# Eight-chunk DLRM tower: final-layer output moved to a pick PSUM bank, two Gram units issued early, prologue and tail reordered, last pair reads split between two DMA queues

A Trainium2 kernel in raw Bass, reviewed for correctness before it was run.

## The reference

~~~python
import numpy as np
import jax
import jax.numpy as jnp
def _softmax(x, axis=-1):
    return jax.nn.softmax(x, axis=axis)
def _gelu(x):
    return jax.nn.gelu(x, approximate=True)
def _silu(x):
    return jax.nn.silu(x)
def _sigmoid(x):
    return jax.nn.sigmoid(x)
def _layernorm(x, axis=-1, eps=1e-05):
    m = jnp.mean(x, axis=axis, keepdims=True)
    v = jnp.var(x, axis=axis, keepdims=True)
    return (x - m) / jnp.sqrt(v + eps)
def _scatter_add(tgt, idx, src, axis=0):
    return tgt.at[idx].add(src)
def _segment_sum(src, seg, n):
    return jax.ops.segment_sum(src, seg, n)
kernel_name = 'mk_dlrm_tower_d1_rec_r8_cf1030'
def setup_inputs(seed: int=0):
    np.random.seed(seed)
    _w = jnp.asarray
    def _rec_inputs():
        import jax
        import jax.numpy as jnp
        _tk = jax.random.key(seed)
        ids = jnp.stack([jax.random.randint(jax.random.fold_in(_tk, 200 + f), (2048,), 0, v, jnp.int32) for f, v in enumerate([125000, 1000, 1250, 12500, 1000, 1250, 12500, 1250, 1250, 1250, 1250, 1250, 12500, 12500, 1000, 1250, 1250, 1250, 12500, 1250, 12500, 1000, 1000, 1250, 12500, 12500])], axis=1)
        tbl_0 = 0.05 * jax.random.normal(jax.random.fold_in(_tk, 500 + 0), (125000, 128), jnp.float32)
        tbl_1 = 0.05 * jax.random.normal(jax.random.fold_in(_tk, 500 + 1), (1000, 128), jnp.float32)
        tbl_2 = 0.05 * jax.random.normal(jax.random.fold_in(_tk, 500 + 2), (1250, 128), jnp.float32)
        tbl_3 = 0.05 * jax.random.normal(jax.random.fold_in(_tk, 500 + 3), (12500, 128), jnp.float32)
        tbl_4 = 0.05 * jax.random.normal(jax.random.fold_in(_tk, 500 + 4), (1000, 128), jnp.float32)
        tbl_5 = 0.05 * jax.random.normal(jax.random.fold_in(_tk, 500 + 5), (1250, 128), jnp.float32)
        tbl_6 = 0.05 * jax.random.normal(jax.random.fold_in(_tk, 500 + 6), (12500, 128), jnp.float32)
        tbl_7 = 0.05 * jax.random.normal(jax.random.fold_in(_tk, 500 + 7), (1250, 128), jnp.float32)
        tbl_8 = 0.05 * jax.random.normal(jax.random.fold_in(_tk, 500 + 8), (1250, 128), jnp.float32)
        tbl_9 = 0.05 * jax.random.normal(jax.random.fold_in(_tk, 500 + 9), (1250, 128), jnp.float32)
        tbl_10 = 0.05 * jax.random.normal(jax.random.fold_in(_tk, 500 + 10), (1250, 128), jnp.float32)
        tbl_11 = 0.05 * jax.random.normal(jax.random.fold_in(_tk, 500 + 11), (1250, 128), jnp.float32)
        tbl_12 = 0.05 * jax.random.normal(jax.random.fold_in(_tk, 500 + 12), (12500, 128), jnp.float32)
        tbl_13 = 0.05 * jax.random.normal(jax.random.fold_in(_tk, 500 + 13), (12500, 128), jnp.float32)
        tbl_14 = 0.05 * jax.random.normal(jax.random.fold_in(_tk, 500 + 14), (1000, 128), jnp.float32)
        tbl_15 = 0.05 * jax.random.normal(jax.random.fold_in(_tk, 500 + 15), (1250, 128), jnp.float32)
        tbl_16 = 0.05 * jax.random.normal(jax.random.fold_in(_tk, 500 + 16), (1250, 128), jnp.float32)
        tbl_17 = 0.05 * jax.random.normal(jax.random.fold_in(_tk, 500 + 17), (1250, 128), jnp.float32)
        tbl_18 = 0.05 * jax.random.normal(jax.random.fold_in(_tk, 500 + 18), (12500, 128), jnp.float32)
        tbl_19 = 0.05 * jax.random.normal(jax.random.fold_in(_tk, 500 + 19), (1250, 128), jnp.float32)
        tbl_20 = 0.05 * jax.random.normal(jax.random.fold_in(_tk, 500 + 20), (12500, 128), jnp.float32)
        tbl_21 = 0.05 * jax.random.normal(jax.random.fold_in(_tk, 500 + 21), (1000, 128), jnp.float32)
        tbl_22 = 0.05 * jax.random.normal(jax.random.fold_in(_tk, 500 + 22), (1000, 128), jnp.float32)
        tbl_23 = 0.05 * jax.random.normal(jax.random.fold_in(_tk, 500 + 23), (1250, 128), jnp.float32)
        tbl_24 = 0.05 * jax.random.normal(jax.random.fold_in(_tk, 500 + 24), (12500, 128), jnp.float32)
        tbl_25 = 0.05 * jax.random.normal(jax.random.fold_in(_tk, 500 + 25), (12500, 128), jnp.float32)
        _rk = jax.random.fold_in(_tk, 7)
        r_dense_output = -0.000520686 + 1.00062 * jax.random.normal(jax.random.fold_in(_rk, 101), (2048, 128), jnp.float32)
        W_top1 = 0.0405887 * jax.random.normal(jax.random.fold_in(_tk, 801), (607, 512), jnp.float32)
        W_top2 = 0.0441942 * jax.random.normal(jax.random.fold_in(_tk, 802), (512, 256), jnp.float32)
        W_top3 = 0.0625 * jax.random.normal(jax.random.fold_in(_tk, 803), (256, 1), jnp.float32)
        b_top1 = jnp.zeros((512,), jnp.float32)
        b_top2 = jnp.zeros((256,), jnp.float32)
        return (r_dense_output, ids, tbl_0, tbl_1, tbl_2, tbl_3, tbl_4, tbl_5, tbl_6, tbl_7, tbl_8, tbl_9, tbl_10, tbl_11, tbl_12, tbl_13, tbl_14, tbl_15, tbl_16, tbl_17, tbl_18, tbl_19, tbl_20, tbl_21, tbl_22, tbl_23, tbl_24, tbl_25, W_top1, b_top1, W_top2, b_top2, W_top3)
    r_dense_output, ids, tbl_0, tbl_1, tbl_2, tbl_3, tbl_4, tbl_5, tbl_6, tbl_7, tbl_8, tbl_9, tbl_10, tbl_11, tbl_12, tbl_13, tbl_14, tbl_15, tbl_16, tbl_17, tbl_18, tbl_19, tbl_20, tbl_21, tbl_22, tbl_23, tbl_24, tbl_25, W_top1, b_top1, W_top2, b_top2, W_top3 = _rec_inputs()
    def _L0_rec_setup():
        import jax, jax.numpy as jnp
        import numpy as np
        B, NUM_SPARSE, D = (2048, 26, 128)
        key = jax.random.key(seed)
        k1, k2 = jax.random.split(key)
        dense_output = jax.random.normal(k1, (B, D), dtype=jnp.float32)
        embeddings = jax.random.normal(k2, (B, NUM_SPARSE, D), dtype=jnp.float32)
        return {'dense_output': dense_output, 'embeddings': embeddings}
    _L0_rec_all = _L0_rec_setup()
    _L0_rec_in = {k: v for k, v in _L0_rec_all.items() if k in ()}
    del _L0_rec_all
    return {'r_dense_output': r_dense_output, 'ids': ids, 'tbl_0': tbl_0, 'tbl_1': tbl_1, 'tbl_2': tbl_2, 'tbl_3': tbl_3, 'tbl_4': tbl_4, 'tbl_5': tbl_5, 'tbl_6': tbl_6, 'tbl_7': tbl_7, 'tbl_8': tbl_8, 'tbl_9': tbl_9, 'tbl_10': tbl_10, 'tbl_11': tbl_11, 'tbl_12': tbl_12, 'tbl_13': tbl_13, 'tbl_14': tbl_14, 'tbl_15': tbl_15, 'tbl_16': tbl_16, 'tbl_17': tbl_17, 'tbl_18': tbl_18, 'tbl_19': tbl_19, 'tbl_20': tbl_20, 'tbl_21': tbl_21, 'tbl_22': tbl_22, 'tbl_23': tbl_23, 'tbl_24': tbl_24, 'tbl_25': tbl_25, 'W_top1': W_top1, 'b_top1': b_top1, 'W_top2': W_top2, 'b_top2': b_top2, 'W_top3': W_top3}
def reference(r_dense_output, ids, tbl_0, tbl_1, tbl_2, tbl_3, tbl_4, tbl_5, tbl_6, tbl_7, tbl_8, tbl_9, tbl_10, tbl_11, tbl_12, tbl_13, tbl_14, tbl_15, tbl_16, tbl_17, tbl_18, tbl_19, tbl_20, tbl_21, tbl_22, tbl_23, tbl_24, tbl_25, W_top1, b_top1, W_top2, b_top2, W_top3):
    import jax
    import jax.numpy as jnp
    def _L0_rec_ref(dense_output, embeddings):
        import jax, jax.numpy as jnp
        import numpy as np
        B, NUM_SPARSE, D = (2048, 26, 128)
        combined = jnp.concatenate([dense_output[:, None, :], embeddings], axis=1)
        interactions = jnp.einsum('bfd,bgd->bfg', combined, combined)
        F = combined.shape[1]
        iu, ju = jnp.triu_indices(F, k=1)
        interactions_flat = interactions[:, iu, ju]
        return jnp.concatenate([dense_output, interactions_flat], axis=1)
    e = jnp.stack([tbl_0[ids[:, 0]], tbl_1[ids[:, 1]], tbl_2[ids[:, 2]], tbl_3[ids[:, 3]], tbl_4[ids[:, 4]], tbl_5[ids[:, 5]], tbl_6[ids[:, 6]], tbl_7[ids[:, 7]], tbl_8[ids[:, 8]], tbl_9[ids[:, 9]], tbl_10[ids[:, 10]], tbl_11[ids[:, 11]], tbl_12[ids[:, 12]], tbl_13[ids[:, 13]], tbl_14[ids[:, 14]], tbl_15[ids[:, 15]], tbl_16[ids[:, 16]], tbl_17[ids[:, 17]], tbl_18[ids[:, 18]], tbl_19[ids[:, 19]], tbl_20[ids[:, 20]], tbl_21[ids[:, 21]], tbl_22[ids[:, 22]], tbl_23[ids[:, 23]], tbl_24[ids[:, 24]], tbl_25[ids[:, 25]]], axis=1)
    z = _L0_rec_ref(r_dense_output, e)
    z = z.reshape(z.shape[0], -1)
    h = jnp.concatenate([z, r_dense_output], axis=1)
    h = jnp.maximum(h @ W_top1 + b_top1, 0.0)
    h = jnp.maximum(h @ W_top2 + b_top2, 0.0)
    y = h @ W_top3
    return y
_drawn_inputs = setup_inputs
def setup_inputs(seed=0):
    import zlib
    import numpy as np
    out = dict(_drawn_inputs(seed))
    spreads = {'b_top1': (0.0, 0.1), 'b_top2': (0.0, 0.1)}
    factors = {}
    for name, (base, spread) in spreads.items():
        noise = np.random.default_rng([zlib.crc32(name.encode()), seed]).standard_normal(out[name].shape)
        drawn = base * np.exp(spread * noise) if base else spread * noise
        out[name] = jnp.asarray(drawn.astype(out[name].dtype))
    for name, factor in factors.items():
        out[name] = (out[name] * factor).astype(out[name].dtype)
    return out
~~~

## The kernel before

This version passed the check below.

~~~python
from contextlib import ExitStack
import numpy as np
import concourse.bass as bass
from concourse import mybir
F32 = mybir.dt.float32
F32R = mybir.dt.float32r
I32 = mybir.dt.int32
ALU = mybir.AluOpType
ACT = mybir.ActivationFunctionType
P = 128
BATCH = 2048
D = 128
VOCAB = [125000, 1000, 1250, 12500, 1000, 1250, 12500, 1250, 1250, 1250, 1250, 1250, 12500,
         12500, 1000, 1250, 1250, 1250, 12500, 1250, 12500, 1000, 1000, 1250, 12500, 12500]
TABLES = len(VOCAB)
F = TABLES + 1
H1, H2 = 512, 256
PICKED = sorted(range(TABLES), key=lambda f: VOCAB[f])[:7]
GATHERED = [f for f in range(TABLES) if f not in PICKED]
RP = 125
BLOCKS = [VOCAB[f] // RP for f in PICKED]
MAX_BLOCKS = max(BLOCKS)
ORDER = GATHERED + PICKED
TURNED = 1 + len(GATHERED)
TILE = 128
CHUNK = 256
TILES = CHUNK // TILE
CHUNKS = BATCH // CHUNK
QUAD = 4
QUADS = TURNED // QUAD
GROUP = 4
GF = GROUP * F
GROUPS = TILE // GROUP
UNIT = 4
UNITS = GROUPS // UNIT
GRAM_BANKS = 3
LENT = max(u for u in range(UNITS) if u % GRAM_BANKS == 2)
BANK = 512
NPICK = len(PICKED)
PAIRS_PICKED = -(-NPICK // 2)
STAGED = 4
HOTS = 3
HALF = F // 2
OFFSETS = [(c, 0, F - 1) for c in range(1, HALF + 1)] + [(HALF + 1, 0, HALF)]
PAIRS = sum(n for _, _, n in OFFSETS)
KP = 117
KSTEPS = PAIRS // KP
assert QUADS == 5 and H2 == 2 * P and UNITS > 2 * KSTEPS
assert TURNED % QUAD == 0 and GROUPS % UNIT == 0 and UNITS % GRAM_BANKS == 2 and PAIRS_PICKED % 2 == 0
assert NPICK == STAGED + 3
assert PAIRS == KP * KSTEPS and all(VOCAB[f] % RP == 0 for f in PICKED)
def pair_runs():
    out, row = [], 0
    for c, f, n in OFFSETS:
        while n:
            take = min(n, KP - row % KP)
            out.append(((F + 1) * f + c, take, row // KP, row % KP))
            f, n, row = f + take, n - take, row + take
    return out
def pair_rows():
    index = {}
    for r in range(F):
        for s in range(r + 1, F):
            index[(r, s)] = D + len(index)
    feature = [0] + [f + 1 for f in ORDER]
    rows = []
    for q, n, _, _ in pair_runs():
        for j in range(n):
            r, s = divmod(q + (F + 1) * j, F)
            rows.append(index[tuple(sorted((feature[r], feature[s])))])
    return rows
def build(nc, dense, ids, ids_t, tables, w_pairs, w_dense, b1, w2, b2, w3, y_out):
    with ExitStack() as ctx:
        def sb(name, shape, dt=F32):
            return ctx.enter_context(nc.sbuf_tensor(name, shape, dt))
        def psum(name, shape):
            return ctx.enter_context(nc.psum_tensor(name, shape, F32))
        def sem(name):
            return ctx.enter_context(nc.semaphore(name))
        gram_dram = nc.dram_tensor("gram_scratch", (TILES, GROUP, F, F, GROUPS), F32, kind="Internal").ap()
        ident = sb("ident", [P, P])
        ids_sb = [sb(f"ids{t}", [P, TABLES], I32) for t in range(TILES)]
        rows_sb = [sb(f"rows{t}", [P, TURNED, D]) for t in range(TILES)]
        feat_sb = [sb(f"feat{t}", [P, GROUPS, GROUP, F]) for t in range(TILES)]
        gram_sb = [sb(f"gram{t}", [P, GF, GROUPS]) for t in range(TILES)]
        table_sb = [sb(f"table{i}", [RP, 2, BLOCKS[i], D], F32R) for i in range(NPICK)]
        picks_sb = sb("picks", [RP, NPICK, CHUNK], I32)
        row_id = {n: sb(f"row_id{n}", [P, n], I32) for n in sorted(set(BLOCKS))}
        hot_sb = [sb(f"hot{i}", [RP, max(BLOCKS[i::HOTS]), CHUNK], F32R) for i in range(HOTS)]
        pairs_raw = sb("pairs_raw", [KP, KSTEPS, CHUNK])
        pairs_sb = sb("pairs", [KP, 2, KSTEPS, CHUNK], F32R)
        dense_sb = sb("dense_t", [P, CHUNK])
        h1_sb = sb("h1", [P, H1 // P, CHUNK])
        h2_sb = sb("h2", [P, H2 // P, CHUNK])
        y_sb = sb("y", [P, BATCH // TILE])
        y_rows = sb("y_rows", [BATCH // TILE, TILE])
        w_pairs_sb = sb("w_pairs_sb", [KP, 2, KSTEPS, H1], F32R)
        w_pairs_stage = gram_sb[1].rearrange("p q n -> p (q n)")[
            0:KP, MAX_BLOCKS * D:MAX_BLOCKS * D + KSTEPS * H1].rearrange("p (k n) -> p k n", k=KSTEPS)
        w_dense_stage = h1_sb.rearrange("p k n -> p (k n)").rearrange("p (k n) -> p k n", k=2)
        w_pairs_last = rows_sb[0].rearrange("p f d -> p (f d)")[0:KP, 0:KSTEPS * H1].rearrange(
            "p (k n) -> p k n", k=KSTEPS)
        w_dsum_sb = sb("w_dsum_sb", [P, H1])
        w2_sb = sb("w2_sb", [P, H1 // P, H2])
        w3_sb = sb("w3_sb", [P, H2 // P])
        b1_sb = sb("b1_sb", [P, H1 // P])
        b2_sb = sb("b2_sb", [P, H2 // P])
        turn_ps = [psum(f"turn{i}", [P, QUAD, TILE]) for i in range(2)]
        pick_ps = [psum(f"pickps{i}", [P, 2, CHUNK]) for i in range(2)]
        gram_ps = [psum(f"gramps{i}", [P, BANK]) for i in range(2)] + [pick_ps[0].rearrange("p i n -> p (i n)")]
        top_ps = [psum(f"top{i}", [P, BANK]) for i in range(2)]
        weights_in = sem("weights_in")
        ident_zero = sem("ident_zero")
        ident_ready = sem("ident_ready")
        staged = [sem(f"staged{i}") for i in range(STAGED)]
        split_high = sem("split_high")
        split_low = sem("split_low")
        ids_in = [sem(f"ids_in{t}") for t in range(TILES)]
        picks_in = sem("picks_in")
        dense_in = [sem(f"dense_in{t}") for t in range(TILES)]
        gathered = [[sem(f"gathered{t}_{q}") for q in range(QUADS)] for t in range(TILES)]
        turned = sem("turned")
        feat_act = sem("feat_act")
        feat_dve = sem("feat_dve")
        hot_made = sem("hot_made")
        picked = sem("picked")
        pick_out = sem("pick_out")
        gram_made = sem("gram_made")
        gram_out = sem("gram_out")
        scratch_in = [sem(f"scratch_in{t}") for t in range(TILES)]
        pairs_in = sem("pairs_in")
        pairs_last = sem("pairs_last")
        pairs_high = sem("pairs_high")
        pairs_low = sem("pairs_low")
        w_high = sem("w_high")
        w_low = sem("w_low")
        w_last_in = sem("w_last_in")
        dense_copied = sem("dense_copied")
        top1_made = sem("top1_made")
        h1_ready = sem("h1_ready")
        top2_made = sem("top2_made")
        h2_ready = sem("h2_ready")
        top3_made = sem("top3_made")
        top_free = sem("top_free")
        y_turned = sem("y_turned")
        y_ready = sem("y_ready")
        y_written = sem("y_written")
        NB1, NB2 = H1 // P, H2 // P
        WEIGHTS = 6
        ACT_QUADS, DVE_QUADS = (QUADS + 1) // 2, QUADS // 2
        runs = pair_runs()
        CALL_A, CALL_B = CHUNKS - 1, CHUNKS
        def columns(call):
            if isinstance(call, int) and call >= CALL_A:
                return slice(TILE * (call - CALL_A), TILE * (call - CALL_A + 1)), TILE
            return slice(0, CHUNK), CHUNK
        def slots_of(q):
            return [f for f in range(QUAD * q, QUAD * q + QUAD) if f > 0]
        def started(c):
            return not isinstance(c, int) or c > 0
        def feat_out(t, q):
            return feat_sb[t][:, :, :, QUAD * q:QUAD * q + QUAD].rearrange("p n s f -> p f s n")
        def feat_in(q):
            return turn_ps[q % 2][:].rearrange("p f (s n) -> p f s n", s=GROUP)
        def last_user(i):
            return max(k for k in range(NPICK) if k % HOTS == i % HOTS)
        def stage(i, n):
            flat = gram_sb[i % STAGED // 2].rearrange("p q n -> p (q n)")
            at = i % 2 * MAX_BLOCKS * D
            return flat[0:RP, at:at + n * D].rearrange("p (j d) -> p j d", d=D)
        block = ctx.enter_context(nc.Block())
        @block.sync
        def _(sp):
            def load_ids(t, c):
                sp.dma_start(ids_sb[t][:], ids[bass.ds(c * CHUNK + t * TILE, TILE), :]).then_inc(ids_in[t], 16)
            def load_dense(t, c):
                sp.dma_start(rows_sb[t][:, 0, :],
                             dense[bass.ds(c * CHUNK + t * TILE, TILE), :]).then_inc(dense_in[t], 16)
            def load_picks(c):
                sp.dma_start(picks_sb[:], ids_t[:, bass.ds(c * CHUNK, CHUNK)].unsqueeze(0)
                             .to_broadcast([RP, NPICK, CHUNK])).then_inc(picks_in, 16)
            def load_table(i):
                sp.dma_start(stage(i, BLOCKS[i]), tables[PICKED[i]].rearrange("(p j) d -> p j d", p=RP)
                             ).then_inc(staged[i % STAGED], 16)
            def next_tile(t, c):
                landed = sp.to_reg(16 * QUAD * c) if started(c - 1) else 16 * QUAD
                landed0 = sp.to_reg(16 * (QUAD - 1) * c) if started(c - 1) else 16 * (QUAD - 1)
                sp.wait_ge(ids_in[t], 16)
                for q in range(1, QUADS):
                    sp.wait_ge(gathered[t][q], landed)
                sp.wait_ge(gathered[t][0], landed0)
                load_ids(t, c)
                freed = QUADS * (TILES * (c - 1) + t) + 1
                if started(c - 1):
                    freed = sp.to_reg(freed)
                sp.wait_ge(dense_in[t], 16)
                sp.wait_ge(turned, freed)
                load_dense(t, c)
            def next_picks(c):
                made = NPICK * c if isinstance(c, int) else sp.to_reg(NPICK * c)
                sp.wait_ge(picks_in, 16)
                sp.wait_ge(hot_made, made)
                load_picks(c)
            def write_gram(t, c):
                sp.wait_ge(gram_out, UNITS * (TILES * c + t + 1))
                for s in range(GROUP):
                    sp.dma_start(gram_dram[t, s].rearrange("f g n -> f (g n)"),
                                 gram_sb[t][F * s:F * s + F, F * s:F * s + F, :]
                                 .rearrange("p g n -> p (g n)")).then_inc(scratch_in[t], 16)
            def read_pairs(c):
                for t in range(TILES):
                    sp.wait_ge(scratch_in[t], 16 * GROUP)
                    sp.wait_ge(scratch_in[t], 16 * GROUP * (c + 1))
                if started(c):
                    split = KSTEPS * c if isinstance(c, int) else sp.to_reg(KSTEPS * c)
                    sp.wait_ge(pairs_low, split)
                flat = gram_dram.rearrange("t s f g n -> (f g) (t s) n")
                for q, n, k, row in runs:
                    sp.dma_start(pairs_raw[row:row + n, k, :].rearrange("p (u n) -> p u n", n=GROUPS),
                                 flat[q:q + (F + 1) * (n - 1) + 1:F + 1]).then_inc(pairs_in, 16)
            def chunk(c, last):
                read = 16 * len(runs) * c if isinstance(c, int) else sp.to_reg(16 * len(runs) * c)
                if not last:
                    next_tile(0, c + 1)
                    next_picks(c + 1)
                sp.wait_ge(scratch_in[0], 16)
                sp.wait_ge(pairs_in, read)
                write_gram(0, c)
                if not last:
                    next_tile(1, c + 1)
                    write_gram(1, c)
                    read_pairs(c)
            def read_tile_pairs(t, done):
                sp.wait_ge(pairs_low, KSTEPS * (CHUNKS - 1))
                sp.wait_ge(scratch_in[t], 16 * GROUP * CHUNKS)
                flat = gram_dram[t].rearrange("s f g n -> (f g) s n")
                for q, n, k, row in runs:
                    sp.dma_start(pairs_raw[row:row + n, k, TILE * t:TILE * t + TILE]
                                 .rearrange("p (s n) -> p s n", n=GROUPS),
                                 flat[q:q + (F + 1) * (n - 1) + 1:F + 1]).then_inc(done, 16)
            load_ids(0, 0)
            load_picks(0)
            load_table(0)
            load_table(1)
            load_ids(1, 0)
            load_table(2)
            load_table(3)
            load_dense(0, 0)
            for i in range(STAGED, NPICK):
                sp.wait_ge(split_low, i - STAGED + 1)
                load_table(i)
            load_dense(1, 0)
            sp.wait_ge(split_low, STAGED)
            sp.dma_start(w_pairs_stage, w_pairs.rearrange("(k p) n -> p k n", p=KP)).then_inc(weights_in, 16)
            sp.dma_start(w_dense_stage, w_dense.rearrange("(k p) n -> p k n", p=P)).then_inc(weights_in, 16)
            sp.dma_start(w2_sb[:], w2.rearrange("(k p) n -> p k n", p=P)).then_inc(weights_in, 16)
            sp.dma_start(w3_sb[:], w3).then_inc(weights_in, 16)
            sp.dma_start(b1_sb[:], b1).then_inc(weights_in, 16)
            sp.dma_start(b2_sb[:], b2).then_inc(weights_in, 16)
            next_picks(1)
            next_tile(0, 1)
            write_gram(0, 0)
            next_tile(1, 1)
            write_gram(1, 0)
            read_pairs(0)
            with sp.Fori(1, CHUNKS - 1) as c:
                chunk(c, False)
            chunk(CHUNKS - 1, True)
            sp.wait_ge(turned, QUADS * (TILES * (CHUNKS - 1) + 1))
            sp.dma_start(w_pairs_last, w_pairs.rearrange("(k p) n -> p k n", p=KP)).then_inc(w_last_in, 16)
            read_tile_pairs(0, pairs_in)
            write_gram(1, CHUNKS - 1)
            read_tile_pairs(1, pairs_last)
            sp.wait_ge(y_ready, 1)
            sp.dma_start(y_out, y_rows[:]).then_inc(y_written, 16)
            sp.wait_ge(y_written, 16)
        @block.gpsimd
        def _(pool):
            def chunk(c):
                for t in range(TILES):
                    pool.wait_ge(ids_in[t], 16 * (c + 1))
                    for q in range(QUADS):
                        if started(c):
                            freed = pool.to_reg(QUADS * (TILES * (c - 1) + t) + q + 1)
                            pool.wait_ge(ids_in[t], 16)
                            pool.wait_ge(turned, freed)
                        for f in slots_of(q):
                            table = ORDER[f - 1]
                            nc.gpsimd.indirect_dma_start(
                                out=rows_sb[t][:, f, :], out_offset=None, in_=tables[table][:, :],
                                in_offset=bass.IndirectOffsetOnAxis(ap=ids_sb[t][:, table:table + 1], axis=0),
                            ).then_inc(gathered[t][q], 16)
            for n in row_id:
                nc.gpsimd.iota(row_id[n][:], pattern=[[1, n]], base=0, channel_multiplier=n).then_inc(ident_ready, 1)
            nc.gpsimd.memset(ident[:], 0.0).then_inc(ident_zero, 1)
            pool.wait_ge(ident_zero, 1)
            nc.gpsimd.affine_select(out=ident[:], in_=ident[:], compare_op=ALU.not_equal, fill=1.0, base=0,
                                    pattern=[[-1, P]], channel_multiplier=1).then_inc(ident_ready, 1)
            chunk(0)
            with pool.Fori(1, CHUNKS) as c:
                chunk(c)
        @block.tensor
        def _(pe):
            def transposes(t, c, q):
                tile = TILES * c + t
                if q == 0:
                    pe.wait_ge(dense_in[t], 16 * (c + 1))
                pe.wait_ge(gathered[t][q], 16 * len(slots_of(q)) * (c + 1))
                before = (ACT_QUADS if q % 2 == 0 else DVE_QUADS) * tile + q // 2
                if not isinstance(before, int) or before > 0:
                    pe.wait_ge(feat_act if q % 2 == 0 else feat_dve, before)
                for j in range(QUAD):
                    last = nc.tensor.transpose(turn_ps[q % 2][:, j, :], rows_sb[t][:, QUAD * q + j, :], ident[:])
                last.then_inc(turned, 1)
            def pick(i, c):
                pe.wait_ge(hot_made, NPICK * c + i + 1)
                if not started(c):
                    pe.wait_ge(split_low, i + 1)
                before = PAIRS_PICKED * c + i // 2 - 1
                if i % 2 == 0 and (started(c) or before > 0):
                    pe.wait_ge(pick_out, before)
                if i == 0 and started(c):
                    pe.wait_ge(gram_out, UNITS * (TILES * c - 1) + LENT + 1)
                for j in range(BLOCKS[i]):
                    for half in range(2):
                        last = nc.tensor.matmul(pick_ps[i // 2 % 2][:, i % 2, :], table_sb[i][:, half, j, :],
                                                hot_sb[i % HOTS][:, j, :], start=(j == 0 and half == 0),
                                                stop=(j == BLOCKS[i] - 1 and half == 1))
                last.then_inc(picked, 1)
            def gram(t, c, u):
                tile = TILES * c + t
                if u == 0:
                    pe.wait_ge(feat_act, ACT_QUADS * (tile + 1))
                    pe.wait_ge(feat_dve, DVE_QUADS * (tile + 1))
                    pe.wait_ge(pick_out, PAIRS_PICKED * (c + 1))
                before = UNITS * tile + (u - GRAM_BANKS + 1 if u >= GRAM_BANKS else u - 1)
                if u >= GRAM_BANKS or (u < 2 and (not isinstance(before, int) or before > 0)):
                    pe.wait_ge(gram_out, before)
                for j in range(UNIT):
                    x = feat_sb[t][:, UNIT * u + j].rearrange("p s f -> p (s f)")
                    last = nc.tensor.matmul(gram_ps[u % GRAM_BANKS][0:GF, GF * j:GF * j + GF], x, x, start=True, stop=True)
                last.then_inc(gram_made, 1)
            def layer1(call, m):
                cols, n = columns(call)
                tail = n < CHUNK
                if m == 0:
                    if not tail:
                        pe.wait_ge(pairs_low, KSTEPS * (call + 1))
                    elif call == CALL_A:
                        pe.wait_ge(w_last_in, 16)
                        pe.wait_ge(pairs_in, 16 * len(runs) * CHUNKS)
                    else:
                        pe.wait_ge(pairs_last, 16 * len(runs))
                    if not tail or call == CALL_A:
                        pe.wait_ge(dense_copied, TILES * (call + 1))
                    pe.wait_ge(top_free, call + 1)
                if m >= 2:
                    pe.wait_ge(h1_ready, NB1 * call + m - 1)
                ps = top_ps[m % 2][:, 0:n]
                for k in range(KSTEPS):
                    if tail:
                        nc.tensor.matmul(ps, w_pairs_last[:, k, P * m:P * m + P], pairs_raw[:, k, cols],
                                         start=(k == 0), stop=False)
                        continue
                    for w_half, x_half in ((0, 0), (0, 1), (1, 0)):
                        nc.tensor.matmul(ps, w_pairs_sb[:, w_half, k, P * m:P * m + P],
                                         pairs_sb[:, x_half, k, :],
                                         start=(k == 0 and w_half == x_half), stop=False)
                nc.tensor.matmul(ps, w_dsum_sb[:, P * m:P * m + P], dense_sb[:, cols],
                                 start=False, stop=True).then_inc(top1_made, 1)
            def layer2(call, m):
                cols, n = columns(call)
                ps = top_ps[m % 2][:, 0:n]
                for k in range(NB1):
                    if m == 0:
                        pe.wait_ge(h1_ready, NB1 * call + max(k, 2) + 1)
                    elif k == 0:
                        pe.wait_ge(h1_ready, NB1 * (call + 1))
                    last = nc.tensor.matmul(ps, w2_sb[:, k, P * m:P * m + P], h1_sb[:, k, cols],
                                            start=(k == 0), stop=(k == NB1 - 1))
                last.then_inc(top2_made, 1)
            def layer3(call):
                cols, n = columns(call)
                pe.wait_ge(h2_ready, NB2 * (call + 1))
                for t in range(n // TILE):
                    at = cols.start + TILE * t
                    for k in range(NB2):
                        last = nc.tensor.matmul(top_ps[0][:, t:t + 1], h2_sb[:, k, at:at + TILE],
                                                w3_sb[:, k:k + 1], start=(k == 0), stop=(k == NB2 - 1))
                last.then_inc(top3_made, 1)
            def gram_b_and_picks(c):
                for u in range(UNITS):
                    gram(1, c - 1, u)
                for i in range(NPICK):
                    pick(i, c)
                    if i > 0 and i <= QUADS:
                        transposes(0, c, i - 1)
            pe.wait_ge(ident_ready, 1 + len(row_id))
            for i in range(NPICK):
                pick(i, 0)
            for q in range(QUADS):
                transposes(0, 0, q)
            for u in range(UNITS):
                gram(0, 0, u)
            for q in range(QUADS):
                transposes(1, 0, q)
            pe.wait_ge(weights_in, 16 * WEIGHTS)
            with pe.Fori(1, CHUNKS - 1) as c:
                gram_b_and_picks(c)
                transposes(1, c, 0)
                transposes(1, c, 1)
                for u in range(UNITS):
                    gram(0, c, u)
                for m in range(NB1):
                    layer1(c - 1, m)
                transposes(1, c, 2)
                layer2(c - 1, 0)
                layer2(c - 1, 1)
                transposes(1, c, 3)
                transposes(1, c, 4)
                layer3(c - 1)
            c = CHUNKS - 1
            gram_b_and_picks(c)
            for u in range(UNITS):
                gram(0, c, u)
            for m in range(NB1):
                layer1(c - 1, m)
            for q in range(QUADS):
                transposes(1, c, q)
            for u in range(UNITS):
                gram(1, c, u)
            layer2(c - 1, 0)
            layer2(c - 1, 1)
            layer3(c - 1)
            for call in (CALL_A, CALL_B):
                for m in range(NB1):
                    layer1(call, m)
                layer2(call, 0)
                layer2(call, 1)
                layer3(call)
            pe.wait_ge(top_free, 1 + CHUNKS + 1)
            nc.tensor.transpose(top_ps[1][0:BATCH // TILE, 0:TILE], y_sb[:], ident[:]).then_inc(y_turned, 1)
        @block.scalar
        def _(act):
            def copy_quad(t, c, q):
                tile = TILES * c + t
                if q == 0 and started(c):
                    act.wait_ge(dense_copied, TILES * (c - 1) + t + 1)
                act.wait_ge(turned, QUADS * tile + q + 1)
                nc.scalar.copy(feat_out(t, q), feat_in(q)).then_inc(feat_act, 1)
            def copy_picked(k, c):
                n = min(2, NPICK - 2 * k)
                act.wait_ge(picked, NPICK * c + min(2 * k + 2, NPICK))
                for t in range(TILES):
                    at = TURNED + 2 * k
                    last = nc.scalar.copy(
                        feat_sb[t][:, :, :, at:at + n].rearrange("p n s f -> p f s n"),
                        pick_ps[k % 2][:, 0:n, TILE * t:TILE * t + TILE].rearrange("p f (s n) -> p f s n", s=GROUP))
                last.then_inc(pick_out, 1)
            def copy_gram(t, c, u):
                if u == 0 and started(c):
                    act.wait_ge(scratch_in[t], 16 * GROUP * c)
                if u == 0 and not started(c):
                    act.wait_ge(split_low, NPICK)
                    if t == 1:
                        act.wait_ge(w_low, 1)
                act.wait_ge(gram_made, UNITS * (TILES * c + t) + u + 1)
                nc.scalar.copy(gram_sb[t][0:GF, :, UNIT * u:UNIT * u + UNIT].rearrange("p q n -> p n q"),
                               gram_ps[u % GRAM_BANKS][0:GF, 0:UNIT * GF].rearrange("p (n q) -> p n q", q=GF)
                               ).then_inc(gram_out, 1)
            def layer1(call, m):
                cols, n = columns(call)
                act.wait_ge(top1_made, NB1 * call + m + 1)
                nc.scalar.activation(h1_sb[:, m, cols], top_ps[m % 2][:, 0:n], ACT.Relu,
                                     bias=b1_sb[:, m:m + 1]).then_inc(h1_ready, 1)
            def split_pairs(c, k):
                if k == 0:
                    act.wait_ge(pairs_in, 16 * len(runs) * (c + 1))
                nc.scalar.copy(pairs_sb[:, 0, k, :], pairs_raw[:, k, :]).then_inc(pairs_high, 1)
            def gram_a_and_split(c):
                for u in range(UNITS):
                    copy_gram(0, c, u)
                    if u % 2 == 0 and u > 0:
                        split_pairs(c - 1, u // 2 - 1)
            def gram_b_and_picks(c):
                for u in range(UNITS):
                    copy_gram(1, c - 1, u)
                for i in range(NPICK):
                    if i % 2 == 1 or i == NPICK - 1:
                        copy_picked(i // 2, c)
                    if i > 0 and i <= QUADS and i % 2 == 1:
                        copy_quad(0, c, i - 1)
            for i in range(NPICK):
                act.wait_ge(staged[i % STAGED], 16 * (i // STAGED + 1))
                nc.scalar.copy(table_sb[i][:, 0], stage(i, BLOCKS[i])).then_inc(split_high, 1)
            for k in range(PAIRS_PICKED):
                copy_picked(k, 0)
            act.wait_ge(weights_in, 16 * WEIGHTS)
            nc.scalar.copy(w_pairs_sb[:, 0], w_pairs_stage).then_inc(w_high, 1)
            for q in range(0, QUADS, 2):
                copy_quad(0, 0, q)
            for u in range(UNITS):
                copy_gram(0, 0, u)
            for q in range(0, QUADS, 2):
                copy_quad(1, 0, q)
            with act.Fori(1, CHUNKS - 1) as c:
                gram_b_and_picks(c)
                copy_quad(1, c, 0)
                gram_a_and_split(c)
                for m in range(NB1):
                    layer1(c - 1, m)
                copy_quad(1, c, 2)
                copy_quad(1, c, 4)
            c = CHUNKS - 1
            gram_b_and_picks(c)
            gram_a_and_split(c)
            for m in range(NB1):
                layer1(c - 1, m)
            for q in range(0, QUADS, 2):
                copy_quad(1, c, q)
            for u in range(UNITS):
                copy_gram(1, c, u)
            for call in (CALL_A, CALL_B):
                for m in range(NB1):
                    layer1(call, m)
        @block.vector
        def _(dve):
            def one_hot(i, c):
                if i == 0:
                    dve.wait_ge(picks_in, 16 * (c + 1))
                before = NPICK * (c - 1) + last_user(i) + 1 if i < HOTS else NPICK * c + i - HOTS + 1
                if started(c) or i >= HOTS:
                    dve.wait_ge(picked, before)
                for j in range(BLOCKS[i]):
                    last = nc.vector.tensor_scalar(hot_sb[i % HOTS][:, j, :], picks_sb[:, i, :],
                                                   row_id[BLOCKS[i]][0:RP, j:j + 1], None, ALU.is_equal)
                last.then_inc(hot_made, 1)
            def copy_quad(t, c, q):
                dve.wait_ge(turned, QUADS * (TILES * c + t) + q + 1)
                nc.vector.tensor_copy(feat_out(t, q), feat_in(q)).then_inc(feat_dve, 1)
            def dense_copies(c):
                dve.wait_ge(feat_act, ACT_QUADS * (TILES * c + 1) + 1)
                for t in range(TILES):
                    nc.vector.tensor_copy(
                        dense_sb[:, TILE * t:TILE * t + TILE].rearrange("p (s n) -> p s n", s=GROUP),
                        feat_sb[t][:, :, :, 0].rearrange("p n s -> p s n")).then_inc(dense_copied, 1)
            def layer2(call, m):
                cols, n = columns(call)
                dve.wait_ge(top2_made, NB2 * call + m + 1)
                nc.vector.tensor_scalar(h2_sb[:, m, cols], top_ps[m % 2][:, 0:n], b2_sb[:, m:m + 1], 0.0,
                                        ALU.add, ALU.max).then_inc(h2_ready, 1)
            def layer3(call):
                cols, n = columns(call)
                at = (CHUNKS - 1) * TILES + cols.start // TILE if n < CHUNK else call * TILES
                dve.wait_ge(top3_made, call + 1)
                nc.vector.tensor_copy(y_sb[:, bass.ds(at, n // TILE)],
                                      top_ps[0][:, 0:n // TILE]).then_inc(top_free, 1)
            def split_pairs(c):
                for k in range(KSTEPS):
                    dve.wait_ge(pairs_high, KSTEPS * c + k + 1)
                    nc.vector.tensor_tensor(pairs_sb[:, 1, k, :], pairs_raw[:, k, :], pairs_sb[:, 0, k, :],
                                            ALU.subtract).then_inc(pairs_low, 1)
            def picks(c):
                for i in range(HOTS, NPICK):
                    one_hot(i, c)
                    if i % 2 == 0:
                        copy_quad(0, c, i - HOTS)
            dve.wait_ge(ident_ready, 1 + len(row_id))
            for i in range(NPICK):
                dve.wait_ge(split_high, i + 1)
                nc.vector.tensor_tensor(table_sb[i][:, 1], stage(i, BLOCKS[i]), table_sb[i][:, 0],
                                        ALU.subtract).then_inc(split_low, 1)
                one_hot(i, 0)
            dve.wait_ge(weights_in, 16 * WEIGHTS)
            nc.vector.tensor_tensor(w_dsum_sb[:], w_dense_stage[:, 0, :], w_dense_stage[:, 1, :],
                                    ALU.add).then_inc(top_free, 1)
            dve.wait_ge(w_high, 1)
            nc.vector.tensor_tensor(w_pairs_sb[:, 1], w_pairs_stage, w_pairs_sb[:, 0],
                                    ALU.subtract).then_inc(w_low, 1)
            for q in range(1, QUADS, 2):
                copy_quad(0, 0, q)
            for i in range(HOTS):
                one_hot(i, 1)
            for q in range(1, QUADS, 2):
                copy_quad(1, 0, q)
            dense_copies(0)
            with dve.Fori(1, CHUNKS - 1) as c:
                picks(c)
                copy_quad(1, c, 1)
                split_pairs(c - 1)
                layer2(c - 1, 0)
                layer2(c - 1, 1)
                copy_quad(1, c, 3)
                layer3(c - 1)
                dense_copies(c)
                for i in range(HOTS):
                    one_hot(i, c + 1)
            c = CHUNKS - 1
            picks(c)
            split_pairs(c - 1)
            copy_quad(1, c, 1)
            copy_quad(1, c, 3)
            dense_copies(c)
            for call in (c - 1, CALL_A, CALL_B):
                layer2(call, 0)
                layer2(call, 1)
                layer3(call)
            dve.wait_ge(y_turned, 1)
            nc.vector.tensor_copy(y_rows[:], top_ps[1][0:BATCH // TILE, 0:TILE]).then_inc(y_ready, 1)
def kernel(**inputs):
    import concourse.bacc as bacc
    from concourse.bass_utils import run_bass_kernel_spmd
    def column_blocks(a):
        return np.ascontiguousarray(np.asarray(a).reshape(-1, P).T)
    w1 = np.asarray(inputs["W_top1"])
    ids = np.ascontiguousarray(inputs["ids"])
    arrays = {
        "dense": np.ascontiguousarray(inputs["r_dense_output"]),
        "ids": ids,
        "ids_t": np.ascontiguousarray(ids.T[PICKED]),
        "w_pairs": np.ascontiguousarray(w1[np.array(pair_rows())]),
        "w_dense": np.concatenate([w1[:D], w1[D + PAIRS:]]),
        "b1": column_blocks(inputs["b_top1"]),
        "w2": np.ascontiguousarray(inputs["W_top2"]),
        "b2": column_blocks(inputs["b_top2"]),
        "w3": column_blocks(inputs["W_top3"]),
    }
    for f in range(TABLES):
        arrays[f"tbl_{f}"] = np.ascontiguousarray(inputs[f"tbl_{f}"])
    nc = bacc.Bacc("TRN2", target_bir_lowering=False, num_devices=1)
    ap = {n: nc.dram_tensor(n, a.shape, mybir.dt.from_np(a.dtype), kind="ExternalInput").ap()
          for n, a in arrays.items()}
    y = nc.dram_tensor("y_out", (BATCH // TILE, TILE), F32, kind="ExternalOutput").ap()
    build(nc, ap["dense"], ap["ids"], ap["ids_t"], [ap[f"tbl_{f}"] for f in range(TABLES)], ap["w_pairs"],
          ap["w_dense"], ap["b1"], ap["w2"], ap["b2"], ap["w3"], y)
    result = run_bass_kernel_spmd(nc, [arrays], core_ids=[0])
    return result.results[0]["y_out"].reshape(BATCH, 1)
~~~

## The change

The change shortens the stretches where engines wait on each other. The final layer's result goes to the second pick bank, so the two `top_ps` banks are released as soon as layer 2 has been read. The first two Gram units of the second tile run before layer 3, and the prologue interleaves picks with transposes as the loop does. In the tail, layer 3 is delayed behind the next layer-1 block, and five of the last fifteen pair reads are issued from GpSimd.

~~~diff
--- before.py
+++ after.py
@@ -33,20 +33,22 @@
 GROUPS = TILE // GROUP
 UNIT = 4
 UNITS = GROUPS // UNIT
 GRAM_BANKS = 3
+EARLY = 2
 LENT = max(u for u in range(UNITS) if u % GRAM_BANKS == 2)
 BANK = 512
 NPICK = len(PICKED)
+POOL_RUNS = 5
 PAIRS_PICKED = -(-NPICK // 2)
 STAGED = 4
 HOTS = 3
 HALF = F // 2
 OFFSETS = [(c, 0, F - 1) for c in range(1, HALF + 1)] + [(HALF + 1, 0, HALF)]
 PAIRS = sum(n for _, _, n in OFFSETS)
 KP = 117
 KSTEPS = PAIRS // KP
-assert QUADS == 5 and H2 == 2 * P and UNITS > 2 * KSTEPS
+assert QUADS == 5 and H2 == 2 * P and UNITS >= 2 * KSTEPS
 assert TURNED % QUAD == 0 and GROUPS % UNIT == 0 and UNITS % GRAM_BANKS == 2 and PAIRS_PICKED % 2 == 0
 assert NPICK == STAGED + 3
 assert PAIRS == KP * KSTEPS and all(VOCAB[f] % RP == 0 for f in PICKED)
 def pair_runs():
@@ -108,8 +110,9 @@
         turn_ps = [psum(f"turn{i}", [P, QUAD, TILE]) for i in range(2)]
         pick_ps = [psum(f"pickps{i}", [P, 2, CHUNK]) for i in range(2)]
         gram_ps = [psum(f"gramps{i}", [P, BANK]) for i in range(2)] + [pick_ps[0].rearrange("p i n -> p (i n)")]
         top_ps = [psum(f"top{i}", [P, BANK]) for i in range(2)]
+        y_ps = pick_ps[1].rearrange("p i n -> p (i n)")[:, 0:TILES]
         weights_in = sem("weights_in")
         ident_zero = sem("ident_zero")
         ident_ready = sem("ident_ready")
         staged = [sem(f"staged{i}") for i in range(STAGED)]
@@ -129,8 +132,9 @@
         gram_out = sem("gram_out")
         scratch_in = [sem(f"scratch_in{t}") for t in range(TILES)]
         pairs_in = sem("pairs_in")
         pairs_last = sem("pairs_last")
+        pairs_last_pool = sem("pairs_last_pool")
         pairs_high = sem("pairs_high")
         pairs_low = sem("pairs_low")
         w_high = sem("w_high")
         w_low = sem("w_low")
@@ -153,8 +157,12 @@
         def columns(call):
             if isinstance(call, int) and call >= CALL_A:
                 return slice(TILE * (call - CALL_A), TILE * (call - CALL_A + 1)), TILE
             return slice(0, CHUNK), CHUNK
+        def run_of_tile(t, q, n, k, row):
+            flat = gram_dram[t].rearrange("s f g n -> (f g) s n")
+            return (pairs_raw[row:row + n, k, TILE * t:TILE * t + TILE].rearrange("p (s n) -> p s n", n=GROUPS),
+                    flat[q:q + (F + 1) * (n - 1) + 1:F + 1])
         def slots_of(q):
             return [f for f in range(QUAD * q, QUAD * q + QUAD) if f > 0]
         def started(c):
             return not isinstance(c, int) or c > 0
@@ -232,13 +240,10 @@
                     read_pairs(c)
             def read_tile_pairs(t, done):
                 sp.wait_ge(pairs_low, KSTEPS * (CHUNKS - 1))
                 sp.wait_ge(scratch_in[t], 16 * GROUP * CHUNKS)
-                flat = gram_dram[t].rearrange("s f g n -> (f g) s n")
-                for q, n, k, row in runs:
-                    sp.dma_start(pairs_raw[row:row + n, k, TILE * t:TILE * t + TILE]
-                                 .rearrange("p (s n) -> p s n", n=GROUPS),
-                                 flat[q:q + (F + 1) * (n - 1) + 1:F + 1]).then_inc(done, 16)
+                for q, n, k, row in (runs if t < TILES - 1 else runs[POOL_RUNS:]):
+                    sp.dma_start(*run_of_tile(t, q, n, k, row)).then_inc(done, 16)
             load_ids(0, 0)
             load_picks(0)
             load_table(0)
             load_table(1)
@@ -298,8 +303,12 @@
                                     pattern=[[-1, P]], channel_multiplier=1).then_inc(ident_ready, 1)
             chunk(0)
             with pool.Fori(1, CHUNKS) as c:
                 chunk(c)
+            pool.wait_ge(pairs_low, KSTEPS * (CHUNKS - 1))
+            pool.wait_ge(scratch_in[1], 16 * GROUP * CHUNKS)
+            for run in runs[:POOL_RUNS]:
+                nc.gpsimd.dma_start(*run_of_tile(1, *run)).then_inc(pairs_last_pool, 16)
         @block.tensor
         def _(pe):
             def transposes(t, c, q):
                 tile = TILES * c + t
@@ -349,12 +358,14 @@
                     elif call == CALL_A:
                         pe.wait_ge(w_last_in, 16)
                         pe.wait_ge(pairs_in, 16 * len(runs) * CHUNKS)
                     else:
-                        pe.wait_ge(pairs_last, 16 * len(runs))
+                        pe.wait_ge(pairs_last, 16 * (len(runs) - POOL_RUNS))
+                        pe.wait_ge(pairs_last_pool, 16 * POOL_RUNS)
                     if not tail or call == CALL_A:
                         pe.wait_ge(dense_copied, TILES * (call + 1))
-                    pe.wait_ge(top_free, call + 1)
+                if tail and m < 2:
+                    pe.wait_ge(h2_ready, NB2 * (call - 1) + m + 1)
                 if m >= 2:
                     pe.wait_ge(h1_ready, NB1 * call + m - 1)
                 ps = top_ps[m % 2][:, 0:n]
                 for k in range(KSTEPS):
@@ -381,47 +392,51 @@
                 last.then_inc(top2_made, 1)
             def layer3(call):
                 cols, n = columns(call)
                 pe.wait_ge(h2_ready, NB2 * (call + 1))
+                pe.wait_ge(top_free, call + 1)
                 for t in range(n // TILE):
                     at = cols.start + TILE * t
                     for k in range(NB2):
-                        last = nc.tensor.matmul(top_ps[0][:, t:t + 1], h2_sb[:, k, at:at + TILE],
+                        last = nc.tensor.matmul(y_ps[:, t:t + 1], h2_sb[:, k, at:at + TILE],
                                                 w3_sb[:, k:k + 1], start=(k == 0), stop=(k == NB2 - 1))
                 last.then_inc(top3_made, 1)
-            def gram_b_and_picks(c):
-                for u in range(UNITS):
-                    gram(1, c - 1, u)
+            def picks(c):
                 for i in range(NPICK):
                     pick(i, c)
                     if i > 0 and i <= QUADS:
                         transposes(0, c, i - 1)
             pe.wait_ge(ident_ready, 1 + len(row_id))
-            for i in range(NPICK):
-                pick(i, 0)
-            for q in range(QUADS):
-                transposes(0, 0, q)
+            picks(0)
             for u in range(UNITS):
                 gram(0, 0, u)
             for q in range(QUADS):
                 transposes(1, 0, q)
+            for u in range(EARLY):
+                gram(1, 0, u)
             pe.wait_ge(weights_in, 16 * WEIGHTS)
             with pe.Fori(1, CHUNKS - 1) as c:
-                gram_b_and_picks(c)
+                for u in range(EARLY, UNITS):
+                    gram(1, c - 1, u)
+                picks(c)
                 transposes(1, c, 0)
                 transposes(1, c, 1)
                 for u in range(UNITS):
                     gram(0, c, u)
                 for m in range(NB1):
                     layer1(c - 1, m)
                 transposes(1, c, 2)
                 layer2(c - 1, 0)
-                layer2(c - 1, 1)
                 transposes(1, c, 3)
                 transposes(1, c, 4)
+                layer2(c - 1, 1)
+                for u in range(EARLY):
+                    gram(1, c, u)
                 layer3(c - 1)
             c = CHUNKS - 1
-            gram_b_and_picks(c)
+            for u in range(EARLY, UNITS):
+                gram(1, c - 1, u)
+            picks(c)
             for u in range(UNITS):
                 gram(0, c, u)
             for m in range(NB1):
                 layer1(c - 1, m)
@@ -430,15 +445,16 @@
             for u in range(UNITS):
                 gram(1, c, u)
             layer2(c - 1, 0)
             layer2(c - 1, 1)
-            layer3(c - 1)
             for call in (CALL_A, CALL_B):
-                for m in range(NB1):
+                layer1(call, 0)
+                layer3(call - 1)
+                for m in range(1, NB1):
                     layer1(call, m)
                 layer2(call, 0)
                 layer2(call, 1)
-                layer3(call)
+            layer3(CALL_B)
             pe.wait_ge(top_free, 1 + CHUNKS + 1)
             nc.tensor.transpose(top_ps[1][0:BATCH // TILE, 0:TILE], y_sb[:], ident[:]).then_inc(y_turned, 1)
         @block.scalar
         def _(act):
@@ -479,41 +495,40 @@
                 nc.scalar.copy(pairs_sb[:, 0, k, :], pairs_raw[:, k, :]).then_inc(pairs_high, 1)
             def gram_a_and_split(c):
                 for u in range(UNITS):
                     copy_gram(0, c, u)
-                    if u % 2 == 0 and u > 0:
-                        split_pairs(c - 1, u // 2 - 1)
-            def gram_b_and_picks(c):
-                for u in range(UNITS):
-                    copy_gram(1, c - 1, u)
+                    if u % 2 == 1 and u < 2 * KSTEPS:
+                        split_pairs(c - 1, u // 2)
+            def copies_of_picks(c):
                 for i in range(NPICK):
                     if i % 2 == 1 or i == NPICK - 1:
                         copy_picked(i // 2, c)
                     if i > 0 and i <= QUADS and i % 2 == 1:
                         copy_quad(0, c, i - 1)
             for i in range(NPICK):
                 act.wait_ge(staged[i % STAGED], 16 * (i // STAGED + 1))
                 nc.scalar.copy(table_sb[i][:, 0], stage(i, BLOCKS[i])).then_inc(split_high, 1)
-            for k in range(PAIRS_PICKED):
-                copy_picked(k, 0)
+            copies_of_picks(0)
             act.wait_ge(weights_in, 16 * WEIGHTS)
             nc.scalar.copy(w_pairs_sb[:, 0], w_pairs_stage).then_inc(w_high, 1)
-            for q in range(0, QUADS, 2):
-                copy_quad(0, 0, q)
             for u in range(UNITS):
                 copy_gram(0, 0, u)
             for q in range(0, QUADS, 2):
                 copy_quad(1, 0, q)
             with act.Fori(1, CHUNKS - 1) as c:
-                gram_b_and_picks(c)
+                for u in range(UNITS):
+                    copy_gram(1, c - 1, u)
+                copies_of_picks(c)
                 copy_quad(1, c, 0)
                 gram_a_and_split(c)
                 for m in range(NB1):
                     layer1(c - 1, m)
                 copy_quad(1, c, 2)
                 copy_quad(1, c, 4)
             c = CHUNKS - 1
-            gram_b_and_picks(c)
+            for u in range(UNITS):
+                copy_gram(1, c - 1, u)
+            copies_of_picks(c)
             gram_a_and_split(c)
             for m in range(NB1):
                 layer1(c - 1, m)
             for q in range(0, QUADS, 2):
@@ -553,9 +568,9 @@
                 cols, n = columns(call)
                 at = (CHUNKS - 1) * TILES + cols.start // TILE if n < CHUNK else call * TILES
                 dve.wait_ge(top3_made, call + 1)
                 nc.vector.tensor_copy(y_sb[:, bass.ds(at, n // TILE)],
-                                      top_ps[0][:, 0:n // TILE]).then_inc(top_free, 1)
+                                      y_ps[:, 0:n // TILE]).then_inc(top_free, 1)
             def split_pairs(c):
                 for k in range(KSTEPS):
                     dve.wait_ge(pairs_high, KSTEPS * c + k + 1)
                     nc.vector.tensor_tensor(pairs_sb[:, 1, k, :], pairs_raw[:, k, :], pairs_sb[:, 0, k, :],
@@ -570,42 +585,47 @@
                 dve.wait_ge(split_high, i + 1)
                 nc.vector.tensor_tensor(table_sb[i][:, 1], stage(i, BLOCKS[i]), table_sb[i][:, 0],
                                         ALU.subtract).then_inc(split_low, 1)
                 one_hot(i, 0)
+                if i == 5:
+                    copy_quad(0, 0, 1)
+            copy_quad(0, 0, 3)
+            for i in range(HOTS):
+                one_hot(i, 1)
             dve.wait_ge(weights_in, 16 * WEIGHTS)
             nc.vector.tensor_tensor(w_dsum_sb[:], w_dense_stage[:, 0, :], w_dense_stage[:, 1, :],
                                     ALU.add).then_inc(top_free, 1)
             dve.wait_ge(w_high, 1)
             nc.vector.tensor_tensor(w_pairs_sb[:, 1], w_pairs_stage, w_pairs_sb[:, 0],
                                     ALU.subtract).then_inc(w_low, 1)
-            for q in range(1, QUADS, 2):
-                copy_quad(0, 0, q)
-            for i in range(HOTS):
-                one_hot(i, 1)
             for q in range(1, QUADS, 2):
                 copy_quad(1, 0, q)
             dense_copies(0)
             with dve.Fori(1, CHUNKS - 1) as c:
                 picks(c)
                 copy_quad(1, c, 1)
                 split_pairs(c - 1)
                 layer2(c - 1, 0)
+                copy_quad(1, c, 3)
                 layer2(c - 1, 1)
-                copy_quad(1, c, 3)
+                dense_copies(c)
+                one_hot(0, c + 1)
                 layer3(c - 1)
-                dense_copies(c)
-                for i in range(HOTS):
+                for i in range(1, HOTS):
                     one_hot(i, c + 1)
             c = CHUNKS - 1
             picks(c)
             split_pairs(c - 1)
             copy_quad(1, c, 1)
             copy_quad(1, c, 3)
             dense_copies(c)
-            for call in (c - 1, CALL_A, CALL_B):
+            layer2(c - 1, 0)
+            layer2(c - 1, 1)
+            for call in (CALL_A, CALL_B):
+                layer3(call - 1)
                 layer2(call, 0)
                 layer2(call, 1)
-                layer3(call)
+            layer3(CALL_B)
             dve.wait_ge(y_turned, 1)
             nc.vector.tensor_copy(y_rows[:], top_ps[1][0:BATCH // TILE, 0:TILE]).then_inc(y_ready, 1)
 def kernel(**inputs):
     import concourse.bacc as bacc
~~~

## The check

The check is the build for the chip, then a run in the instruction-level simulator with its race detector on. The run must end, and the outputs must be finite and agree with the reference within bounds. The ways it can end:

A. it passes
B. a data race: two accesses to the same memory (SBUF, PSUM or DRAM) that nothing orders, a PSUM bank conflict among them
C. a semaphore race: a wait that different increments can meet, or an increment or clear that is not ordered with a wait and can change what the wait sees
D. deadlock or hang: instructions wait on each other for ever, whether the build finds the cycle, the simulator stops, or the run times out
E. NaN or inf turns up in an output or on the way
F. wrong values: finite, but they differ from the reference by more than the check allows
G. a read of memory that was never written or still holds another tile's data, or an access out of bounds
H. the build refuses the kernel: no space, an operand or instruction that the hardware rules do not allow, or a check of the builder such as low-precision accumulation
I. the chip stops the program with an error

## The review, before the run

Constants: UNITS=8, QUADS=5, NPICK=7, KSTEPS=3, 15 runs, CHUNKS=8. The three Gram banks are the two `gramps` banks and `pick_ps[0]`.

**`y_ps` in `pick_ps[1]` (least trusted).**
- Picks 2, 3 and 6 write this bank, and ACT copies it out.
- Layer3(c-1) follows `gram(0, c, 0)` on PE, which waits `pick_out >= 4(c+1)`. ACT has therefore finished with the bank.
- The next writer is `pick(2, c+1)`. Its `pick_out` wait says nothing about the DVE read of `y_ps`.
- Its `hot_made >= 7(c+1)+3` wait does. DVE runs `one_hot(0, c+1)`, `layer3(c-1)`, `one_hot(1)`, `one_hot(2)`, so the third increment follows the read. Only picks 0 and 1, in the other bank, may go earlier.
- This holds for the last picks too: `one_hot(2, 7)` comes after `layer3(5)` in trip 6.
- Layer 3 over layer 3: `top_free >= call+1` counts the `w_dsum` increment plus calls 0..call-1. The total is 10, matching the final `1 + CHUNKS + 1`.
- Each `start` clears written-bits over the whole bank. The t=0 group is closed before t=1 starts, so its data survives.

**`top_ps` without the old `top_free` wait in layer1.**
- In the loop, PE passed `h2_ready >= 2*call` in layer3(call-1) before layer1(call).
- In the tail, layer1(7,0) waits 13, layer1(7,1) waits 14, and layer1(8) waits 15 and 16. These are exactly the DVE reads of the same bank.
- m>=2 and layer 2 still wait on `h1_ready`.
- `w_dsum_sb` is now covered by `dense_copied >= 2`, which DVE posts after the sum. The same chain protects `h1_sb`, where `w_dense_stage` lives.

**Early Gram units.**
- `gram(1, c, 0)` waits for all feature copies, `pick_out`, and `gram_out >= 8*tile-1`; u=1 waits `8*tile`. These cover units 6 and 7 of the previous tile in their banks.
- Units 2..7 follow in the next trip, so `gram_made` stays in ACT's order.
- DVE's `copy_quad(1,c,3)` now precedes layer2(c-1,1), matching PE, so no cycle forms.
- Overwriting `gram_sb[1]`, which held the weight stage, is ordered by `feat_dve >= 4`, posted after `w_low`.

**Prologue.**
- T2 needs ACT's quad 0, and T3 needs DVE's `copy_quad(0,0,1)` after `one_hot(5,0)`.
- That one-hot needs `picked >= 3`, already met. The copy needs `turned >= 2`, already met.
- `one_hot(0,1)` needs `picks_in >= 32`. SP issues that load after `hot_made >= 7`, with no dependence on later DVE work.

**Splits and dense copies.**
- `split_pairs` moves to u=1,3,5, giving k=0,1,2. Read_pairs(c-1) needs `gram_out >= 16c`, which ACT has already posted.
- `pairs_sb` reuse follows `gram_made`, posted after the previous layer 1.
- `dense_copies(c)` follows layer2(c-1), so layer 1 has finished reading `dense_sb`.

**Tail reads.**
- Pool waits `pairs_low >= 21` and `scratch_in[1] >= 512`, both final totals, before overwriting `pairs_raw`.
- Pool takes five k=0 runs (rows 0..116) and SP takes ten k=1,2 runs. Destinations are disjoint.
- PE waits 160 and 80, the full sums. This matters because, as the Trainium skill's "DMA: Bandwidth & Descriptors" says, only a full completion count shows that data landed.
- There is no cast, and the queue needs none.
- Layer3(call-1) now follows layer1(call,0). DVE runs layer3(call-1) before layer2(call), so `h2_sb` is not overwritten early.

**Other checks.** PSUM still uses eight banks. Shapes of `y_ps` slices and `run_of_tile` match the old operands. Numerics and weight layouts are unchanged, and no new buffer is read before it is written.

The remaining doubt is the indirect `hot_made` ordering. It rests on DVE completing in order, as the old code already did for `w_pairs_sb`.

A 0.88, B 0.05, C 0.015, D 0.02, E 0.005, F 0.01, G 0.01, H 0.01, I 0.0

Forecast: A

## The result

The version passed the check.

## An earlier try

An earlier version of this change failed with a data race:

~~~text
PsumBankConflict: PSUM bank conflict (core 0): Activation READ(top0) and the earlier PE WRITE(top0) both use PSUM bank 6, partitions 0-31, and nothing orders them: the earlier instruction is PE instruction #2160 and engine Activation is only synchronized with PE instructions through #2156. Two engines may not access one 2048-byte PSUM bank within the same 32-partition quadrant at the same time, reads included and whether or not their bytes overlap (here partitions 0-127 on PE and 0-127 on Activation): the bank is one single-ported RAM per partition and the hardware does not arbitrate. On trn2 the NEFF runs to completion and NRT reports TRAINIUM_NC_ERROR_TYPE_PSUM_COLLISION (NRT_EXEC_COMPLETED_WITH_ERR, code 1004), a colliding read can return corrupted data and a colliding Activation or DVE write is mostly dropped; measured for every pairing of a PE write, an Activation read or write and a DVE read or write in one block, clean across quadrants and across banks. Order the two with a semaphore wait, or put them on different banks. (neuron-cc's scheduler fences such pairs, in a pass concourse does not run; Tile serializes the accesses to each PSUM bank.)
[cut]
~~~

From that version to this one:

~~~diff
--- before.py
+++ after.py
@@ -111,7 +111,7 @@
         pick_ps = [psum(f"pickps{i}", [P, 2, CHUNK]) for i in range(2)]
         gram_ps = [psum(f"gramps{i}", [P, BANK]) for i in range(2)] + [pick_ps[0].rearrange("p i n -> p (i n)")]
         top_ps = [psum(f"top{i}", [P, BANK]) for i in range(2)]
-        y_ps = top_ps[0][:, CHUNK:CHUNK + TILES]
+        y_ps = pick_ps[1].rearrange("p i n -> p (i n)")[:, 0:TILES]
         weights_in = sem("weights_in")
         ident_zero = sem("ident_zero")
         ident_ready = sem("ident_ready")
~~~

## Which parts matter

Each of these was run through the same check:

- the change without its part at lines 557 to 607 (from `top_ps[0][:, 0:n // TILE]).then_inc(top_free, 1)`) of the kernel before: deadlocked ("DeadlockException: Deadlock detected! / simulate(): machine quiescent with 22 timeline(s) still parked — deadlock: /   core 0 I-1792: parked on SemWait { wait: SyncWait { sync_type: semaphore, id: 128, ant_name: Some("picked"), wait_mode: sem_ge_imm, wait_value: Some(6), wait_reg: None }, receive_overhead_ns: 8 }")

## Why

**Where the final result lives.** This is the riskiest place, and the earlier try decides it. There `y_ps` was `top_ps[0][:, CHUNK:CHUNK + TILES]`, the bank of layer 1's even blocks.
- The new tail issues `layer1(call, 0)` and then `layer3(call - 1)`.
- ACT's read for m=0 waits only for `top1_made`, which `layer1(call, 0)` posts. So the layer-3 matmuls can write bank 6 while ACT reads it.
- The message fits `CALL_A`: ACT is synchronized through #2156 and the write is #2160. `layer3(6)` has 2 tiles × 2 steps = 4 matmuls. That identification is counted from the code; the message names no call.
- Disjoint columns do not help, since the conflict is per bank.

Moving `y_ps` to `pick_ps[1]` was the only edit from that try to this version.

**The new bank's other users.** Picks 2, 3 and 6 write `pick_ps[1]`, and ACT copies them out.
- Before layer 3, `pe.wait_ge(pick_out, PAIRS_PICKED * (c + 1))` in `gram(0, c, 0)` shows that ACT has finished.
- Toward the next writer, DVE's order is `one_hot(0, c + 1)`, `layer3(c - 1)`, then the other two one-hots. `pick(2, c + 1)` waits `hot_made >= 7(c+1)+3`, so the `y_ps` read is behind it.
- With all three one-hots before `layer3(c - 1)`, the counted waits would no longer order that read and pick 2 (not run).

**The prologue.** PE now runs `picks(0)`, so `transposes(0, 0, 3)` stands after pick 4 and before pick 5. It waits for `feat_dve >= 1`. The new DVE code has `if i == 5: copy_quad(0, 0, 1)`, which needs only `turned >= 2`, posted by a transpose that PE issues before pick 3.

The run without the DVE part shows what the old order does:
- PE parks at `transposes(0, 0, 3)` waiting for `feat_dve`; pick 5 stands after it.
- DVE's first `copy_quad` stands after `dve.wait_ge(w_high, 1)`.
- ACT's `w_high` copy stands after `copies_of_picks(0)`, in which `copy_picked(2, 0)` waits `picked >= 6`, that is, for pick 5.

The printed wait on `picked` with value 6 matches ACT's place in this cycle. The printed part of the message names one parked timeline, so the other two are read from the code. That run also restored the old layer-3 read; it stopped before that could matter.

**Layer 1 without `top_free`.** In the loop, `layer3(call - 1)` has already waited `h2_ready >= 2*call`, so DVE has read both `top_ps` banks. In the tail, `layer1(7, 0)` comes before `layer3(6)`, and `if tail and m < 2` supplies 13. For m=1 the preceding layer 3 already waits for the same count. Dropping the m=0 wait would leave DVE's read of `top_ps[0]` unordered by any line found (not run).

**Reuse of `y_ps`.** `layer3(call)` waits `top_free >= call + 1`: one increment from `w_dsum_sb` and one per earlier call. The total is 10, the final `1 + CHUNKS + 1`.

**Early Gram units.** `EARLY = 2` keeps units 0 and 1 in the two `gramps` banks. Their `gram_out` waits, `8*tile-1` and `8*tile`, cover units 6 and 7 of the tile before.

**Split pair reads.** Thirteen offsets of 26 and one of 13, cut at 117, give five runs per k-step. GpSimd therefore writes k=0 and SP writes k=1 and 2. PE waits 160 and 80, the full sums, on separate semaphores.

**What is not settled.** Only the bank choice and the DVE part have runs behind them. The other orderings rest on counting and on the pass itself.

## On a chip

The pass shows no timing: whether the five reads issued from GpSimd and the later layer-3 placement save time on a chip is not shown. Guarding the `y_ps` read through a later one-hot's `hot_made` increment relies on DVE instructions finishing in order; the Trainium skill's "PSUM — Partial Sum Buffer" calls the VectorE queue strict FIFO, but no chip run is shown.

## The review in hindsight

The forecast was right. The deciding step was to name `y_ps` as the least trusted place and to look past the `pick_out` wait: "Its `hot_made >= 7(c+1)+3` wait does." The prologue bullet on T3 and `copy_quad(0,0,1)` also checked exactly the dependency whose absence deadlocked in the partial run.

Two statements are loose.
- "Only picks 0 and 1, in the other bank, may go earlier" is too wide. Pick 1 waits for `one_hot(1, c + 1)`, which follows `layer3(c - 1)`, so only pick 0 can.
- "`dense_copies(c)` follows layer2(c-1)" holds in the loop but not for c=7, where it stands before `layer2(c - 1, 0)`. There `copy_quad(1, c, 1)` orders it: it waits for a transpose that PE issues after `layer1(6)`.

Neither changes the outcome.

## What to carry to other kernels

When a result moves to another PSUM bank, list every user of that whole bank and find the wait between each pair on different engines; disjoint columns were no protection in the earlier try. When a later stage is delayed behind the next stage's first block, check which increment releases that block's reader, because writes issued after that increment are not covered by it. When one engine's stream is interleaved differently, reorder its partners to match and walk the prologue as well as the loop: the same PE order with the old DVE order deadlocked.
